# A change to a kernel

A Trainium2 kernel in raw Bass. Each change is traced through the code before it is run; then its result is given, and at the end why.

## The inputs

The reference program's inputs, by name, type and shape:

~~~text
x: float32 [128, 32, 512]
cond_512: float32 [128, 64]
L0_cond_weights: float32 [4, 32, 32, 3]
L0_cond_biases: float32 [4, 32]
L0_cond_mod_w: float32 [4, 32, 64]
L0_cond_mod_b: float32 [4, 32]
L0_ffn_W: float32 [512, 512]
L0_ffn_bias: float32 [512]
L0_ffn_A: float32 [16, 16, 512]
L0_ffn_Bf: float32 [16, 512, 16]
L0_ffn_coeffs: float32 [16]
L0_ffn_scales: float32 [16]
L1_cond_weights: float32 [4, 32, 32, 3]
L1_cond_biases: float32 [4, 32]
L1_cond_mod_w: float32 [4, 32, 64]
L1_cond_mod_b: float32 [4, 32]
L1_ffn_W_base: float32 [512, 512]
L1_ffn_b_base: float32 [512]
L1_ffn_W_router: float32 [8, 512]
L1_ffn_lora_A: float32 [8, 16, 512]
L1_ffn_lora_B: float32 [8, 512, 16]
L2_cond_weights: float32 [4, 32, 32, 3]
L2_cond_biases: float32 [4, 32]
L2_cond_mod_w: float32 [4, 32, 64]
L2_cond_mod_b: float32 [4, 32]
L2_ffn_gate: float32 [8, 16]
L2_ffn_kernel: float32 [512, 512]
L2_ffn_bias: float32 [512]
L2_ffn_lora_A: float32 [16, 32, 512]
L2_ffn_lora_B: float32 [16, 512, 32]
L2_ffn_lora_A_shared: float32 [32, 512]
L2_ffn_lora_B_shared: float32 [512, 32]
L3_cond_weights: float32 [4, 32, 32, 3]
L3_cond_biases: float32 [4, 32]
L3_cond_mod_w: float32 [4, 32, 64]
L3_cond_mod_b: float32 [4, 32]
L3_ffn_W_up: float32 [512, 512]
L3_ffn_gate_w: float32 [4, 512]
L3_ffn_expert_bias: float32 [4]
L3_ffn_lora_A: float32 [4, 8, 512]
L3_ffn_lora_B: float32 [4, 512, 8]
~~~

## The kernel

This version passes the check below. Parts that the changes do not touch are left out, as marked.

~~~python
from contextlib import ExitStack
import numpy as np
import concourse.bass as bass
from concourse import mybir
SAMPLES, CH, LEN = 128, 32, 512
LAYERS, CONVS, TAPS, STYLE = 4, 4, 3, 64
P = 128
ROWS = P // CH
GROUP = ROWS * ROWS
GROUPS = SAMPLES // GROUP
ITERS = GROUPS // 2
KB = LEN // P
HALO = LEN + 2
E1, R1 = 8, 16
R2 = 32
E3, R3 = 4, 8
SCALE = 1.0 / float(np.sqrt(CH * TAPS ** 2))
EPS = 1e-08
Z1 = E1 * R1 + 2 * E1
Z23 = 2 * R2
LORA1_SCALE = 2.0
LOWEST = -3.0e38
F32 = mybir.dt.float32
F32R = mybir.dt.float32r
PASSES = ((0, 0), (0, 1), (1, 0))
ALU = mybir.AluOpType
ACT = mybir.ActivationFunctionType
AX = mybir.AxisListType
T_A, T_A2, T_B, T_B2, T_S = 0, CONVS, CONVS + 1, CONVS + 2, CONVS + 4
T_E = T_S + 1
KINDS = T_E + 4
GF = 2 * ROWS
RAW, TAPS_V, GHOSTS = 2 * TAPS - 1, 2 * TAPS + 2, 2
PAIRS_V = ((3, 0), (1, 1), (5, -1))
PAD = 2
ON_ACT, ON_DVE = (0, 2), (1, 3)
DOWN = (
# ... lines 38 to 40 left out
DOWN_FACTORS = (0.125, 0.375)
def product_tiles(pe, banks, keep, l):
    for s, at, first, count in (*((t, CH * t, 0, TAPS) for t in range(TAPS)),
                                (TAPS, RAW * CH, TAPS - 1, 1), (TAPS + 1, (RAW + 1) * CH, 0, 1)):
        for d in range(ROWS):
            for r in range(ROWS):
                rows, c = slice(CH * r, CH * (r + 1)), (r + d) % ROWS
                last = pe.matmul(banks[r][CH * c:CH * (c + 1), at:at + count * CH], keep["up"][rows, l, s],
                                 keep["w2s"][rows, (r + c) % ROWS, first * CH:(first + count) * CH],
                                 start=(s == 0), stop=True, skip_group_check=True)
    return last
def conv0_tiles(pe, banks, keep, l):
    for t in range(TAPS):
        for d in range(ROWS):
            for r in range(ROWS):
                rows, c = slice(CH * r, CH * (r + 1)), (r + d) % ROWS
                last = pe.matmul(banks[r][CH * c:CH * (c + 1)], keep["cw"][rows, 0, l, t],
                                 keep["xs"][rows, (r + c) % ROWS, t:t + LEN],
                                 start=(t == 0), stop=(t == TAPS - 1), skip_group_check=True)
    return last
# ... lines 61 to 64 left out
    for i, (tap, count, parity, start, length, at) in enumerate(steps):
# ... lines 66 to 74 left out
def down_tiles(pe, banks, keep, l, u):
    for t in range(TAPS):
        for d in range(ROWS):
            for h in range(2):
                rows, c = slice(2 * CH * h, 2 * CH * (h + 1)), (2 * h + d) % ROWS
                a = (2 * u + h - c) % ROWS
                last = pe.matmul(banks[2 * u + h][CH * a:CH * (a + 1)], keep["down"][rows, l, t],
                                 keep["y2"][u][rows, c, t:t + LEN],
                                 start=(t == 0), stop=(t == TAPS - 1), skip_group_check=True)
    return last
def setup_program(nc, ctx, io, keep, scratch):
    def sb(name, shape, dt=F32):
        return ctx.enter_context(nc.sbuf_tensor(name, shape, dt))
    def sem(name):
        return ctx.enter_context(nc.semaphore(name))
    LK = LAYERS * CONVS
    GR = GROUPS * ROWS
# ... lines 92 to 99 left out
    SIDES = (0, 1, 3, 2, 2)
# ... lines 101 to 106 left out
    BIASES = LAYERS * 3 * 2 * GR
# ... lines 108 to 112 left out
    DN = LAYERS * TAPS * CH
# ... lines 114 to 125 left out
    a1, b1 = flat[:, 0:KB * P].rearrange("p (k n) -> p k n", k=KB), flat[:, KB * P:KB * P + LEN]
# ... lines 127 to 137 left out
    bank_a, bank_b = keep["bank_a"], keep["bank_b"]
# ... lines 139 to 148 left out
        sem(n) for n in ("mod_done", "mod_ready", "square_ready", "var_done", "var_ready",
                         "root_ready", "chain", "a_ready", "table_ready"))
    squares, sum_ready, blocks, pads_zero, up_ready, scale_ready, down_ready = (
        sem(n) for n in ("squares", "sum_ready", "blocks", "pads_zero", "up_ready", "scale_ready", "down_ready"))
    w2_out, w0_copied = sem("w2_out"), sem("w0_copied")
    bias_w_ready, bias_v_ready, bias_done, bias_copied = (
        sem(n) for n in ("bias_w_ready", "bias_v_ready", "bias_done", "bias_copied"))
    mix_done, b0_ready, w0_done, w0_ready, w2_done, w2_ready, gm_ready = (
        sem(n) for n in ("mix_done", "b0_ready", "w0_done", "w0_ready", "w2_done", "w2_ready", "gm_ready"))
    a2_done, b2_done, a2_hi, a2_lo, b2_hi, b2_lo = (
        sem(n) for n in ("a2_done", "b2_done", "a2_hi", "a2_lo", "b2_hi", "b2_lo"))
# ... lines 160 to 170 left out
    def column(kind, r):
        return table[:, 0, 0, kind, r:r + 1]
    with nc.Block() as block:
# ... lines 174 to 209 left out
        def _(act):
# ... lines 211 to 235 left out
            def products(n):
                act.wait_ge(keep["pr_done"], n + 1)
                if n:
                    act.wait_ge(keep["wv_ready"], n)
                for r in range(ROWS):
                    a.activation(raw_v[:, r, 1:RAW + 1].rearrange("p k o -> p (k o)"), bank_a[r][:, 0:RAW * CH],
                                 ACT.Copy).then_inc(keep["raw_ready"], 1)
                    a.activation(wv[:, r, TAPS_V:].rearrange("p k o -> p (k o)"),
                                 bank_a[r][:, RAW * CH:(RAW + GHOSTS) * CH], ACT.Copy).then_inc(keep["ghosts_ready"], 1)
            def evacuate_2(u):
                scale, bank = (T_A + 2, T_A2)[u], (bank_b, bank_a)[u]
                act.wait_ge(keep["c2_done"], u + 1)
                for r in ON_ACT:
                    a.activation(y2[u][:, r, 1:LEN + 1], bank[r][:], ACT.Identity, bias=column(T_B2 + u, r),
                                 scale=column(scale, r)).then_inc(keep["y2_act"], 1)
            products(0)
            for p in range(KB):
# ... lines 253 to 258 left out
                act.wait_ge(w0_done, p + 1)
                a.activation(w0_add[:, p], bank_a[p][:], ACT.Copy).then_inc(w0_copied, 1)
            act.wait_ge(bias_done, 1)
            for i in range(2):
                a.activation(bias_2[:, 2 * i:2 * i + 2].rearrange("p l k u f -> p (l k u f)"),
                             bank_a[i][:, 0:2 * 3 * 2 * GR], ACT.Copy).then_inc(bias_copied, 1)
            act.wait_ge(table_ready, 1)
            evacuate_2(0)
# ... lines 267 to 277 left out
            for name, raw, hi, *_ in small:
                act.wait_ge(loaded[name], 16 * (len(PASSES) if name == "b3" else 1))
                a.activation(hi, raw, ACT.Copy).then_inc(small_hi, 1)
            for h in range(2):
# ... lines 282 to 285 left out
        def _(pool):
            g = nc.gpsimd
            def scaled_weights(n):
                if n:
                    pool.wait_ge(keep["pr_done"], n)
                g.tensor_tensor(w2s[:], cw[:, 2, 0].rearrange("p t o -> p (t o)").unsqueeze(1)
                                .broadcast_to((P, ROWS, TAPS * CH)),
                                table[:, 0, 0, T_A + 1, ROWS * n:ROWS * (n + 1)].unsqueeze(2)
                                .broadcast_to((P, ROWS, TAPS * CH)), ALU.mult).then_inc(keep["w2s_ready"], 1)
            def scaled_input(n):
                for b in range(ROWS):
                    pool.wait_ge(keep["x_loaded"][b], 16 * (n + 1))
                    g.tensor_tensor(xs[:, b, 1:LEN + 1], keep["x_in"][:, b],
                                    column(T_S, ROWS * n + b).broadcast_to((P, LEN)),
                                    ALU.mult).then_inc(keep["xs_ready"], 1)
            def blurred(n):
                pool.wait_ge(keep["raw_ready"], ROWS * (n + 1))
                for i, (src, dst, at) in enumerate(((raw_v, sum_v[0], 1), (sum_v[0], sum_v[1], 1), (sum_v[1], wv, 0))):
                    if i:
                        pool.wait_ge(keep["v_sums"], 2 * n + i)
                    count = RAW + 1 + i
                    ins = g.tensor_tensor(dst[:, :, at:at + count].rearrange("p r k o -> p r (k o)"),
                                          src[:, :, 0:count].rearrange("p r k o -> p r (k o)"),
                                          src[:, :, 1:count + 1].rearrange("p r k o -> p r (k o)"), ALU.add)
                    ins.then_inc(keep["v_sums"] if i < 2 else keep["wv_ready"], 1)
            pool.wait_ge(loaded["cw"], 16)
            pool.wait_ge(scale_ready, 1)
# ... lines 313 to 341 left out
        def _(dve):
            v = nc.vector
            steps = 0
            def then(ins):
                nonlocal steps
                steps += 1
                ins.then_inc(chain, 1)
                dve.wait_ge(chain, steps)
            def wide(small_, n):
                return small_.unsqueeze(2).broadcast_to((P, small_.shape[1], n))
# ... lines 352 to 370 left out
            def m(k, side):
                return mod[:, :, k, side].rearrange("p l (i c) -> p i l c", i=ITERS)
            def m_v(k, u):
                return mod_v[:, :, k, u].rearrange("p l (i c) -> p i l c", i=ITERS)
            def d(side):
                return demod[:, :, side].rearrange("p l (i c) -> p i l c", i=ITERS)
            def bias(k):
                return conv_b[:, :, k].unsqueeze(1).unsqueeze(3).broadcast_to((P, ITERS, LAYERS, GF))
            S_SIDE = 0
# ... lines 380 to 432 left out
            def blocks_of(terms):
                out, (t0, f0), *rest = terms
                out = w_dn[:, :, out]
                if not rest:
                    v.tensor_copy(out, part_dn[:, :, t0, f0]).then_inc(blocks, 1)
                    return
                (t1, f1), *rest = rest
                ins = v.tensor_tensor(out, part_dn[:, :, t0, f0], part_dn[:, :, t1, f1], ALU.add)
                for t2, f2 in rest:
                    then(ins)
                    ins = v.tensor_tensor(out, out, part_dn[:, :, t2, f2], ALU.add)
                ins.then_inc(blocks, 1)
# ... lines 445 to 464 left out
            def evacuate_2(u):
                scale, bank = (T_A + 2, T_A2)[u], (bank_b, bank_a)[u]
                dve.wait_ge(keep["c2_done"], u + 1)
                for r in ON_DVE:
                    v.tensor_scalar(y2[u][:, r, 1:LEN + 1], bank[r][:], column(scale, r), column(T_B2 + u, r),
                                    ALU.mult, ALU.add).then_inc(keep["y2_dve"], 1)
                dve.wait_ge(keep["y2_dve"], 2 * u + 2)
                dve.wait_ge(keep["y2_act"], 2 * u + 2)
                ends = y2[u][:, :, 1:LEN + 1:LEN - 1]
                v.tensor_tensor(ends, ends, table[:, 0, 0, T_E + 2 * u:T_E + 2 * u + 2, 0:ROWS]
                                .rearrange("p e r -> p r e"), ALU.add).then_inc(keep["y2_ends"], 1)
# ... lines 476 to 495 left out
        def _(pe):
# ... lines 497 to 503 left out
            for l in range(LAYERS):
                for k in range(2):
                    for g in range(ROWS):
                        last = pe.matmul(mod_v_ps[CH * g:CH * (g + 1), l, k].rearrange("p u f -> p (u f)"),
                                         mod_w[:, CONVS * l + 2 + k], cond_v[:, g].rearrange("s u f -> s (u f)"),
                                         start=True, stop=True)
            last.then_inc(mod_done, 1)
            pe.wait_ge(sum_ready, 1)
            pe.wait_ge(square_ready, 1)
            for l in range(LAYERS):
                for i, k in enumerate(SIDES):
                    out = var_last_ps[:, l] if i == 4 else var_ps[:, l, i]
                    for r in range(ROWS):
                        rows = slice(CH * r, CH * (r + 1))
                        last = pe.matmul(out[rows], sq[rows, l, k, 0], mod_sq[rows, l, i], start=True, stop=True)
            last.then_inc(var_done, 1)
            pe.wait_ge(up_ready, 1)
            pe.wait_ge(keep["w2s_ready"], 1)
            pe.wait_ge(mod_ready, 3)
            product_tiles(pe, bank_a, keep, 0).then_inc(keep["pr_done"], 1)
            pe.wait_ge(keep["xs_ready"], ROWS)
            pe.wait_ge(pads_zero, 1)
# ... lines 526 to 528 left out
            pe.wait_ge(loaded["a0"], 16)
            pe.wait_ge(keep["raw_ready"], ROWS)
            pe.wait_ge(keep["ghosts_ready"], ROWS)
            for p in range(KB):
                for kk in range(2):
                    last = pe.matmul(bank_a[p][:], a0[:, kk, p * P:(p + 1) * P], b0[:, kk], start=(kk == 0), stop=(kk == 1))
                last.then_inc(w0_done, 1)
            pe.wait_ge(bias_w_ready, 1)
            pe.wait_ge(bias_v_ready, 1)
            pe.wait_ge(w0_copied, 2)
            for l in range(LAYERS):
                for kind in range(3):
                    at = (l % 2 * 3 + kind) * 2 * GR
                    for r in range(ROWS):
                        rows = slice(CH * r, CH * (r + 1))
                        last = pe.matmul(bank_a[l // 2][rows, at:at + 2 * GR], bias_w[rows, l, r % 2, kind],
                                         bias_v[rows, l].rearrange("p u f -> p (u f)"), start=True, stop=True)
            last.then_inc(bias_done, 1)
            pe.wait_ge(keep["y0_act"], 2)
            pe.wait_ge(keep["y0_dve"], 2)
# ... lines 549 to 551 left out
            pe.wait_ge(bias_copied, 2)
            conv2_tiles(pe, bank_a, keep, 1).then_inc(keep["c2_done"], 1)
            pe.wait_ge(loaded["as2"], 16)
            pe.wait_ge(loaded["bs2"], 16)
            pe.wait_ge(keep["y2_ends"], 1)
            for p in range(KB):
                pe.matmul(w2_ps[p][:], as2[:, p * P:(p + 1) * P], bs2[:], start=True, stop=True).then_inc(w2_done, 1)
            pe.wait_ge(keep["w2s_ready"], 2)
            pe.wait_ge(keep["y2_ends"], 2)
            product_tiles(pe, bank_a, keep, 0).then_inc(keep["pr_done"], 1)
            pe.wait_ge(gm_ready, 4)
            pe.wait_ge(loaded["a2"], 16)
            pe.wait_ge(loaded["b2"], 16)
            g2 = gmat[:].rearrange("p k b r -> p k (b r)")
            for banks, raw, done, added in ((b2_ps, b2, b2_done, 2), (a2_ps, a2, a2_done, KB)):
                pe.wait_ge(w2_ready, added)
                for h in range(2):
                    for kk in range(4):
                        last = pe.matmul(banks[h][:], g2[:, kk, h * P:(h + 1) * P], raw[:, kk],
                                         start=(kk == 0), stop=(kk == 3))
                    last.then_inc(done, 1)
            pe.wait_ge(down_ready, 1)
            pe.wait_ge(keep["raw_ready"], 2 * ROWS)
            pe.wait_ge(keep["ghosts_ready"], 2 * ROWS)
            for u in range(2):
                down_tiles(pe, bank_a, keep, 0, u).then_inc(keep["dn_done"], 1)
def main_program(nc, ctx, io, keep, scratch):
    def sb(name, shape, dt=F32):
        return ctx.enter_context(nc.sbuf_tensor(name, shape, dt))
    def sem(name):
        return ctx.enter_context(nc.semaphore(name))
    x_in = keep["x_in"]
    x = [keep["x0"], sb("x1", [P, ROWS, LEN])]
    xs, y0, w2s, raw_v, sum_v, wv = (keep[n] for n in ("xs", "y0", "w2s", "raw_v", "sum_v", "wv"))
    y2, y3 = keep["y2"], keep["y3"]
    y3t = [sb(f"y3t_{part}", [P, KB, GROUP * CH], F32R) for part in ("hi", "lo")]
    z_raw = sb("z_raw", [P, GROUP * CH])
    logits = sb("logits", [P, GROUP * CH])
    z_sum = sb("z_sum", [P, ROWS, Z23])
    z = sb("z", [P, ROWS, P])
    zt = [sb(f"zt_{part}", [P, GROUP * CH], F32R) for part in ("hi", "lo")]
    lg, r_a, r_b, oh, oh2, ex = (sb(n, [P, ROWS, E1]) for n in ("lg", "r_a", "r_b", "oh", "oh2", "ex"))
    m1, m2, ix, den = (sb(n, [P, ROWS]) for n in ("m1", "m2", "ix", "den"))
    w_raw, w_sum = keep["w_raw"], keep["w_sum"]
    w = [[sb(f"w{u}_{part}", [P, KB, LEN], F32R) for part in ("hi", "lo")] for u in range(2)]
    out_tiles = [sb(f"out_tile{u}", [P, LEN]) for u in range(2)]
    ident = keep["ident"]
    bank_a, bank_b = keep["bank_a"], keep["bank_b"]
    z_ps, logit_ps = bank_b[0], bank_b[1]
    zt_ps = logit_ps
    lin_ps = [bank_b[2], bank_b[3], bank_b[0], bank_b[1]]
    x_loaded = keep["x_loaded"]
    adapters_loaded = sem("adapters_loaded")
    w_raw_loaded, w_hi, w_lo, w_kept = (sem(n) for n in ("w_raw_loaded", "w_hi", "w_lo", "w_kept"))
    eff_done, w_sum_ready = sem("eff_done"), sem("w_sum_ready")
    w_loaded = [sem(f"w_loaded{u}") for u in range(2)]
    stored = [sem(f"stored{u}") for u in range(2)]
    xs_ready, xb_ready, c2_done, dn_done = (keep[n] for n in ("xs_ready", "xb_ready", "c2_done", "dn_done"))
    tr_done = sem("tr_done")
    c0_done, pr_done, w2s_ready, v_sums, wv_ready, raw_ready, ghosts_ready, y0_act, y0_dve = (
        keep[n] for n in ("c0_done", "pr_done", "w2s_ready", "v_sums", "wv_ready", "raw_ready", "ghosts_ready",
                          "y0_act", "y0_dve"))
    y2_act, y2_dve, y2_ends = (keep[n] for n in ("y2_act", "y2_dve", "y2_ends"))
    y3_act, y3_dve = sem("y3_act"), sem("y3_dve")
    y3t_hi, y3t_ready = sem("y3t_hi"), sem("y3t_ready")
    lin_done, x_ready = sem("lin_done"), sem("x_ready")
    z_done, z_raw_ready, z_turned, exp_in, exp_done, z_ready, zt_done, zt_hi, zt_ready, rchain = (
        sem(n) for n in ("z_done", "z_raw_ready", "z_turned", "exp_in", "exp_done", "z_ready", "zt_done", "zt_hi",
                         "zt_ready", "rchain"))
    STEP = 2 * LAYERS
    PHASES = ITERS * STEP
    EFF = (1, 4)
    def layer(n):
        return n % STEP // 2
    def group(n):
        return 2 * (n // STEP) + n % 2
    def tiles(n, t):
        return ROWS * n + t
    def evacuated(n, t=2):
        return 2 * n + t
    USES = 5
    def use(n):
        return USES * (n // STEP) + (0, 1, 2 + n % 2, 4)[layer(n)]
    MADE = [u for u in range(USES * ITERS) if u < USES or u % USES in (2, 3)]
    MADE_IN = {(0, 1, STEP - 5, STEP - 3, STEP - 2)[u % USES] + STEP * (u // USES): u for u in MADE}
    def made(u, t):
        return KB * MADE.index(u) + t
    def loads(u):
        return sum(1 for v in range(USES, u + 1) if v % 2 == u % 2 and v not in MADE)
    def before(n, layers):
        return sum(1 for i in range(n) if layer(i) in layers)
    def biased(n, t):
        return ROWS * before(n, (0, 1, 2)) + t
    def column(n, kind, r):
        at = ROWS * (n % 2) + r
        return keep["tab"][:, n // STEP, layer(n), kind, at:at + 1]
    def columns(n, kind):
        at = ROWS * (n % 2)
        return keep["tab"][:, n // STEP, layer(n), kind, at:at + ROWS]
    with nc.Block() as block:
        @block.sync
        def _(sp):
            def load_x(G):
                for b in range(ROWS):
                    sp.dma_start(x_in[:, b], io["x"][G][:, b]).then_inc(x_loaded[b], 16)
            def load_adapters(it):
                for g in range(2):
                    for j, (i_a, i_b) in enumerate(PASSES):
                        rows = slice(R2 * j, R2 * (j + 1))
                        sp.dma_start(keep["a2s"][rows, g].bitcast(F32),
                                     scratch["a2"][i_a][2 * it + g]).then_inc(adapters_loaded, 16)
                        sp.dma_start(keep["b2s"][rows, g].bitcast(F32),
                                     scratch["b2"][i_b][2 * it + g]).then_inc(adapters_loaded, 16)
            def load_raw(l):
                src = scratch["w2"] if l == 2 else io["w"][:, l]
                sp.dma_start(w_raw[:], src).then_inc(w_raw_loaded, 16)
            def keep_weights(u, l):
                sp.wait_ge(w_lo, made(u, KB))
                for i in range(2):
                    sp.dma_start(scratch["w"][i, l], w[u % 2][i][:].bitcast(F32)).then_inc(w_kept, 16)
            def load_weights(u, l):
                for i in range(2):
                    sp.dma_start(w[u % 2][i][:].bitcast(F32), scratch["w"][i, l]).then_inc(w_loaded[u % 2], 16)
# ... lines 675 to 678 left out
            load_raw(1)
            for n in range(1, PHASES + 1):
                l, it = layer(n), n // STEP
                if n % STEP < 2 and n + 1 < PHASES:
                    if n % 2 == 0:
                        sp.wait_ge(xb_ready, biased(n, ROWS))
                        load_x(group(n) + 1)
                    elif group(n) + 1 < GROUPS:
                        sp.wait_ge(xb_ready, biased(n, ROWS))
                        load_x(group(n) + 1)
                if n < 2:
                    keep_weights(1, 1)
                    load_raw(2)
                if n == STEP - 3:
                    sp.wait_ge(w_sum_ready, 2 * KB)
                    load_raw(3)
# ... lines 695 to 700 left out
                if n % STEP == STEP - 1 and it + 1 < ITERS:
                    sp.wait_ge(lin_done, tiles(n - 1, 0))
                    sp.wait_ge(w_kept, 32 * 3)
                    load_weights(USES * (it + 1), 0)
                if n % STEP == 1 and 0 < it < ITERS:
                    sp.wait_ge(lin_done, tiles(n - 1, 0))
                    load_weights(USES * it + 1, 1)
                if n % STEP == STEP - 2 and 0 < it:
                    sp.wait_ge(lin_done, tiles(n - 1, 0))
                    load_weights(USES * it + 4, 3)
                m = n - 1
                if m >= 0 and layer(m) == LAYERS - 1:
                    for b in range(ROWS):
                        sp.wait_ge(x_ready, tiles(m, b + 1))
                        sp.dma_start(io["out"][group(m)][:, b], out_tiles[b % 2][:]).then_inc(stored[b % 2], 16)
            for u in range(2):
                sp.wait_ge(stored[u], 16 * GROUPS * 2)
        @block.gpsimd
        def _(pool):
            g_ = nc.gpsimd
            def scaled_weights(n):
                pool.wait_ge(pr_done, n)
                g_.tensor_tensor(w2s[:], keep["cw"][:, 2, layer(n)].rearrange("p t o -> p (t o)").unsqueeze(1)
                                 .broadcast_to((P, ROWS, TAPS * CH)),
                                 columns(n, T_A + 1).unsqueeze(2).broadcast_to((P, ROWS, TAPS * CH)),
                                 ALU.mult).then_inc(w2s_ready, 1)
            def blurred(n):
                pool.wait_ge(raw_ready, tiles(n, ROWS))
                chain_ = ((raw_v, sum_v[0], 1), (sum_v[0], sum_v[1], 1), (sum_v[1], wv, 0))
                for i, (src, dst, at) in enumerate(chain_):
                    if i:
                        pool.wait_ge(v_sums, 2 * n + i)
                    count = RAW + 1 + i
                    ins = g_.tensor_tensor(dst[:, :, at:at + count].rearrange("p r k o -> p r (k o)"),
                                           src[:, :, 0:count].rearrange("p r k o -> p r (k o)"),
                                           src[:, :, 1:count + 1].rearrange("p r k o -> p r (k o)"), ALU.add)
                    ins.then_inc(v_sums if i < 2 else wv_ready, 1)
            for n in range(1, PHASES):
                l, g = layer(n), n % 2
                src = x[g] if l else x_in
                for b in range(ROWS if n > 1 else 0):
                    if l:
                        pool.wait_ge(x_ready, tiles(n - 2, b + 1))
                    else:
                        pool.wait_ge(x_loaded[b], 16 * (group(n) + 1))
# ... lines 746 to 755 left out
                if l < LAYERS - 1:
                    for b in range(ROWS):
                        if l == 0 and n >= 2:
                            pool.wait_ge(x_ready, tiles(n - 2, b + 1))
                        nc.gpsimd.tensor_tensor(x[g][:, b], src[:, b], keep["ob"][:, l], ALU.add).then_inc(xb_ready, 1)
                if n + 1 < PHASES:
# ... lines 762 to 764 left out
        def _(act):
            a = nc.scalar
            def evacuate_0(n):
                act.wait_ge(c0_done, n + 1)
                for r in ON_ACT:
                    a.activation(y0[:, r, PAD:PAD + LEN], bank_b[r][:], ACT.Identity, bias=column(n, T_B, r), scale=column(n, T_A, r)).then_inc(y0_act, 1)
            def evacuate_2(n, u):
                scale, bank = (T_A + 2, T_A2)[u], (bank_b, bank_a)[u]
                act.wait_ge(c2_done, 2 * n + u + 1)
                for r in ON_ACT:
                    a.activation(y2[u][:, r, 1:LEN + 1], bank[r][:], ACT.Identity, bias=column(n, T_B2 + u, r), scale=column(n, scale, r)).then_inc(y2_act, 1)
            def evacuate_3(n):
                for u in range(2):
                    act.wait_ge(dn_done, 2 * n + u + 1)
                    r = ON_ACT[u]
                    a.activation(y3[:, r], bank_a[r][:], ACT.Identity, bias=keep["cb3"][:, layer(n):layer(n) + 1], scale=column(n, T_A + 3, r)).then_inc(y3_act, 1)
            def products(n):
                act.wait_ge(pr_done, n + 1)
                act.wait_ge(wv_ready, n)
                for r in range(ROWS):
                    a.activation(raw_v[:, r, 1:RAW + 1].rearrange("p k o -> p (k o)"), bank_a[r][:, 0:RAW * CH],
                                 ACT.Copy).then_inc(raw_ready, 1)
                    a.activation(wv[:, r, TAPS_V:].rearrange("p k o -> p (k o)"),
                                 bank_a[r][:, RAW * CH:(RAW + GHOSTS) * CH], ACT.Copy).then_inc(ghosts_ready, 1)
            def turned(m):
                for k in range(KB):
                    act.wait_ge(tr_done, tiles(m, k + 1))
                    a.activation(y3t[0][:, k], bank_a[k][:], ACT.Copy).then_inc(y3t_hi, 1)
            def adapter(m):
                l = layer(m)
                if l in (1, 3):
                    act.wait_ge(z_done, before(m, (1, 3)) + 1)
                if l == 1:
                    a.activation(z_raw[:], z_ps[:], ACT.Copy)
                    a.activation(logits[0:2 * E1], logit_ps[0:2 * E1], ACT.Copy).then_inc(z_raw_ready, 1)
                elif l == 3:
                    a.activation(z_raw[:], z_ps[:], ACT.Copy).then_inc(z_raw_ready, 1)
            def exponentials(m):
                if layer(m) == 1:
                    act.wait_ge(exp_in, before(m, (1,)) + 1)
                    a.activation(ex[:], r_a[:], ACT.Exp).then_inc(exp_done, 1)
            def adapter_turned(m):
                if layer(m) in (1, 3):
                    rows = E1 * R1 if layer(m) == 1 else len(PASSES) * E3 * R3
                    act.wait_ge(zt_done, before(m, (1, 3)) + 1)
                    a.activation(zt[0][0:rows], zt_ps[0:rows], ACT.Copy).then_inc(zt_hi, 1)
            def weights_hi(u):
                raw = w_raw
                if u % USES in (2, 3):
                    raw = w_sum
                    act.wait_ge(w_sum_ready, KB * (2 * (u // USES) + u % USES - 1))
                    act.wait_ge(lin_done, tiles(STEP * (u // USES) + 2 * (u % USES - 1), 0))
                    if u < USES:
                        act.wait_ge(w_kept, 32 * (u - 1))
                else:
                    if u:
                        act.wait_ge(w_raw_loaded, 16 * (u - (u == 4)))
                    if u == 4:
                        act.wait_ge(lin_done, tiles(STEP - 3, 0))
                for k in range(KB):
                    a.activation(w[u % 2][0][:, k], raw[:, k], ACT.Copy).then_inc(w_hi, 1)
            evacuate_3(0)
            weights_hi(0)
            for n in range(1, PHASES + 1):
                m, convolve = n - 1, n < PHASES
                if convolve:
                    evacuate_0(n)
# ... lines 832 to 836 left out
                exponentials(m)
                if n + 1 < PHASES:
                    products(n + 1)
                adapter_turned(m)
# ... lines 841 to 844 left out
        @block.vector
        def _(dve):
            v = nc.vector
            steps = 0
            def then(ins):
                nonlocal steps
                steps += 1
                ins.then_inc(rchain, 1)
                dve.wait_ge(rchain, steps)
            def evacuate_0(n):
                dve.wait_ge(c0_done, n + 1)
                for r in ON_DVE:
                    v.tensor_scalar(y0[:, r, PAD:PAD + LEN], bank_b[r][:], column(n, T_A, r), column(n, T_B, r),
                                    ALU.mult, ALU.add).then_inc(y0_dve, 1)
            def evacuate_2(n, u):
                scale, bank = (T_A + 2, T_A2)[u], (bank_b, bank_a)[u]
                dve.wait_ge(c2_done, 2 * n + u + 1)
                for r in ON_DVE:
                    v.tensor_scalar(y2[u][:, r, 1:LEN + 1], bank[r][:], column(n, scale, r), column(n, T_B2 + u, r),
                                    ALU.mult, ALU.add).then_inc(y2_dve, 1)
                dve.wait_ge(y2_dve, tiles(n, 2 * u + 2))
                dve.wait_ge(y2_act, tiles(n, 2 * u + 2))
                ends = y2[u][:, :, 1:LEN + 1:LEN - 1]
                at = ROWS * (n % 2)
                v.tensor_tensor(ends, ends, keep["tab"][:, n // STEP, layer(n), T_E + 2 * u:T_E + 2 * u + 2, at:at + ROWS]
                                .rearrange("p e r -> p r e"), ALU.add).then_inc(y2_ends, 1)
            def evacuate_3(n):
                for u in range(2):
                    dve.wait_ge(dn_done, 2 * n + u + 1)
                    r = ON_DVE[u]
                    v.tensor_scalar(y3[:, r], bank_a[r][:], column(n, T_A + 3, r), keep["cb3"][:, layer(n):layer(n) + 1],
                                    ALU.mult, ALU.add).then_inc(y3_dve, 1)
            def turned(m):
                for k in range(KB):
                    dve.wait_ge(y3t_hi, tiles(m, k + 1))
                    v.tensor_tensor(y3t[1][:, k], bank_a[k][:], y3t[0][:, k].bitcast(F32),
                                    ALU.subtract).then_inc(y3t_ready, 1)
            def residual(m, b):
                l, g = layer(m), m % 2
                dve.wait_ge(lin_done, tiles(m, b + 1))
                if l < LAYERS - 1:
                    dve.wait_ge(xb_ready, biased(m, b + 1))
                    result = x[g][:, b]
                else:
                    result = out_tiles[b % 2][:]
                    if group(m) or b >= 2:
                        dve.wait_ge(stored[b % 2], 16 * (2 * group(m) + b // 2))
                v.tensor_tensor(result, lin_ps[b][:], x[g][:, b], ALU.add).then_inc(x_ready, 1)
            def wide(small, e):
                return small[:].unsqueeze(2).broadcast_to((P, ROWS, e))
            def best(scores, e, mask, top):
                iota = keep["iota"][:, 0:e].unsqueeze(1).broadcast_to((P, ROWS, e))
                then(v.tensor_reduce(top[:], scores, AX.X, ALU.max))
                then(v.tensor_tensor(r_b[:, :, 0:e], scores, wide(top, e), ALU.is_equal))
                then(v.tensor_tensor(r_b[:, :, 0:e], r_b[:, :, 0:e], iota, ALU.mult))
                then(v.tensor_reduce(ix[:], r_b[:, :, 0:e], AX.X, ALU.min))
                then(v.tensor_tensor(mask[:, :, 0:e], wide(ix, e), iota, ALU.is_equal))
            def gated(m):
                l = layer(m)
                if l not in (1, 3):
                    return
                e, r = (E1, R1) if l == 1 else (E3, R3)
                dve.wait_ge(z_turned, before(m, (1, 3)) + 1)
                if l == 1:
                    parts = logit_ps[:].rearrange("p (t c) -> p t c", c=P)
                    then(v.tensor_copy(lg[:], parts[:, :, 0:e]))
                    then(v.tensor_tensor(lg[:], lg[:], parts[:, :, e:2 * e], ALU.add))
                else:
                    parts = z_ps[:].rearrange("p (t c) -> p t c", c=P)
                    then(v.tensor_copy(z_sum[:], parts[:, :, 0:Z23]))
                    then(v.tensor_tensor(z_sum[:], z_sum[:], parts[:, :, Z23:2 * Z23], ALU.add))
                    then(v.tensor_tensor(lg[:, :, 0:e], z_sum[:, :, e * r:e * r + e],
                                         keep["eb3"][:].unsqueeze(1).broadcast_to((P, ROWS, e)), ALU.add))
                best(lg[:, :, 0:e], e, oh, m1)
                if l == 1:
                    v.tensor_tensor(r_a[:], lg[:], wide(m1, e), ALU.subtract).then_inc(exp_in, 1)
                    then(v.scalar_tensor_tensor(out=lg[:], in0=oh[:], scalar=LOWEST, in1=lg[:],
                                                op0=ALU.mult, op1=ALU.add))
                    best(lg[:], e, oh2, m2)
# ... lines 924 to 928 left out
                    then(v.scalar_tensor_tensor(out=oh[:], in0=oh[:], scalar=LORA1_SCALE, in1=wide(den, e),
                                                op0=ALU.mult, op1=ALU.mult))
                copies = 1 if l == 1 else len(PASSES)
                for t in range(ROWS):
                    low = z_ps[:, P * t:P * t + e * r] if l == 1 else z_sum[:, t, 0:e * r]
                    ins = v.tensor_tensor(
                        z[:, t, 0:copies * e * r].rearrange("p (c e r) -> p c e r", c=copies, r=r),
# ... lines 936 to 938 left out
                ins.then_inc(z_ready, 1)
            def effective(m, half):
                if m % STEP not in EFF:
                    return
                e = 2 * (m // STEP) + EFF.index(m % STEP)
                dve.wait_ge(w_raw_loaded, 16 * (2 if m < STEP else 4))
                if e:
                    u = USES * ((e - 1) // 2) + 2 + (e - 1) % 2
                    dve.wait_ge(w_lo, made(u, KB))
                for k in (2 * half, 2 * half + 1):
                    dve.wait_ge(eff_done, KB * e + k + 1)
                    v.tensor_tensor(w_sum[:, k], bank_b[k][:], w_raw[:, k], ALU.add).then_inc(w_sum_ready, 1)
            def adapter_turned(m):
                l = layer(m)
                if l in (1, 3):
                    rows = slice(0, E1 * R1) if l == 1 else slice(2 * E3 * R3, 3 * E3 * R3)
                    dve.wait_ge(zt_hi, before(m, (1, 3)) + 1)
                    v.tensor_tensor(zt[1 if l == 1 else 0][rows], zt_ps[rows], zt[0][rows].bitcast(F32),
                                    ALU.subtract).then_inc(zt_ready, 1)
            evacuate_3(0)
            v.memset(logits[:], 0.0)
            for n in range(1, PHASES + 1):
                m, convolve = n - 1, n < PHASES
                if convolve:
                    evacuate_0(n)
                turned(m)
                plain = layer(m) in (0, 2)
                if convolve:
                    evacuate_2(n, 0)
# ... lines 968 to 983 left out
        def _(pe):
            def conv0(n):
                if n >= 2:
                    pe.wait_ge(x_ready, tiles(n - 2, ROWS))
                    if (n - 2) % STEP in EFF:
                        pe.wait_ge(w_sum_ready, summed(n - 2) + KB)
                pe.wait_ge(xs_ready, tiles(n, ROWS))
                conv0_tiles(pe, bank_b, keep, layer(n)).then_inc(c0_done, 1)
            def products(n):
                pe.wait_ge(w2s_ready, n + 1)
                pe.wait_ge(y2_ends, 2 * n)
                product_tiles(pe, bank_a, keep, layer(n)).then_inc(pr_done, 1)
            def conv2(n, u):
                if u == 0:
                    pe.wait_ge(y0_act, evacuated(n))
                    pe.wait_ge(y0_dve, evacuated(n))
                    pe.wait_ge(wv_ready, n + 1)
                    pe.wait_ge(ghosts_ready, tiles(n, ROWS))
                elif n:
                    pe.wait_ge(y3t_ready, tiles(n - 1, KB))
                conv2_tiles(pe, (bank_b, bank_a)[u], keep, u).then_inc(c2_done, 1)
            def down(n, u):
                pe.wait_ge(y2_ends, 2 * n + 2)
                if n + 1 < PHASES:
                    pe.wait_ge(raw_ready, tiles(n + 1, ROWS))
                    pe.wait_ge(ghosts_ready, tiles(n + 1, ROWS))
                down_tiles(pe, bank_a, keep, layer(n), u).then_inc(dn_done, 1)
            def turn(m):
                pe.wait_ge(y3_act, evacuated(m))
                pe.wait_ge(y3_dve, evacuated(m))
                for k in range(KB):
                    for b in range(ROWS):
                        ins = pe.transpose(bank_a[k][:, P * b:P * (b + 1)], y3[:, b, P * k:P * (k + 1)], ident[:])
                    ins.then_inc(tr_done, 1)
            def adapter(m, convolve):
                l = layer(m)
                if l not in (1, 3):
                    return
                pe.wait_ge(y3t_ready, tiles(m, KB))
                if convolve:
                    pe.wait_ge(y2_ends, 2 * (m + 1) + 1)
                else:
                    pe.wait_ge(x_ready, tiles(m - 1, ROWS))
                if l == 1:
                    for k in range(KB):
                        for i, (ai, yi) in enumerate(PASSES):
                            pe.matmul(z_ps[:], keep["a1"][ai][:, k], y3t[yi][:, k],
                                      start=(k == 0 and i == 0), stop=(k == KB - 1 and i == 2))
                ps, columns, weights_ = (logit_ps, 2 * E1, keep["r1"]) if l == 1 else (z_ps, 2 * Z23, keep["a3"])
                for k in range(KB):
                    for yi in range(2):
                        ins = pe.matmul(ps[0:columns], weights_[:, k], y3t[yi][:, k],
                                        start=(k == 0 and yi == 0), stop=(k == KB - 1 and yi == 1))
                ins.then_inc(z_done, 1)
            def effective(m, half):
                if m % STEP not in EFF:
                    return
                g = EFF.index(m % STEP)
                pe.wait_ge(adapters_loaded, 192 * (m // STEP + 1))
                if half:
                    pe.wait_ge(x_ready, tiles(m, 2))
                for k in (2 * half, 2 * half + 1):
                    pe.matmul(bank_b[k][:], keep["a2s"][:, g, P * k:P * (k + 1)], keep["b2s"][:, g],
                              start=True, stop=True).then_inc(eff_done, 1)
            def to_tokens(m):
                l = layer(m)
                if l not in (1, 3):
                    return
                pe.wait_ge(z_raw_ready, before(m, (1, 3)) + 1)
                for t in range(ROWS):
                    tokens = slice(P * t, P * (t + 1))
                    ins = pe.transpose(z_ps[:, tokens], z_raw[:, tokens], ident[:])
                    if l == 1:
                        ins = pe.transpose(logit_ps[:, tokens], logits[:, tokens], ident[:])
                ins.then_inc(z_turned, 1)
            def adapter_turn(m):
                l = layer(m)
                if l not in (1, 3):
                    return
                rows = E1 * R1 if l == 1 else len(PASSES) * E3 * R3
                pe.wait_ge(z_ready, before(m, (1, 3)) + 1)
                for t in range(ROWS):
                    ins = pe.transpose(zt_ps[0:rows, P * t:P * (t + 1)], z[:, t, 0:rows], ident[:])
                ins.then_inc(zt_done, 1)
            def base(m, b):
                l = layer(m)
                for k in range(KB):
                    for i, (yi, wi) in enumerate(PASSES):
                        ins = pe.matmul(lin_ps[b][:], y3t[yi][:, k, P * b:P * (b + 1)], w[use(m) % 2][wi][:, k],
                                        start=(k == 0 and i == 0), stop=(k == KB - 1 and i == 2 and l in (0, 2)))
                if l in (0, 2):
                    ins.then_inc(lin_done, 1)
            def adapted(m, b):
                l = layer(m)
                if l not in (1, 3):
                    return
                tokens = slice(P * b, P * (b + 1))
                if l == 1:
                    for i, (zi, bi) in enumerate(PASSES):
                        ins = pe.matmul(lin_ps[b][:], zt[zi][:, tokens], keep["b1"][bi][:], start=False, stop=(i == 2))
                else:
                    ins = pe.matmul(lin_ps[b][:], zt[0][0:len(PASSES) * E3 * R3, tokens], keep["b3s"][:],
                                    start=False, stop=True)
                ins.then_inc(lin_done, 1)
            def weights(m, convolve):
                if convolve:
                    pe.wait_ge(y2_ends, 2 * (m + 1) + 1)
                u = use(m)
                if u in MADE:
                    pe.wait_ge(w_lo, made(u, KB))
                else:
                    pe.wait_ge(w_loaded[u % 2], 32 * loads(u))
            def linear_back(m):
                adapter_turn(m)
                base(m, 2)
                pe.wait_ge(zt_ready, before(m, (1, 3)) + 1)
                for b in range(3):
                    adapted(m, b)
                base(m, 3)
                adapted(m, 3)
            def summed(m):
                return KB * (2 * (m // STEP) + EFF.index(m % STEP))
            for n in range(1, PHASES + 1):
                m, convolve = n - 1, n < PHASES
                adapts = layer(m) in (1, 3)
                if convolve:
                    conv0(n)
                turn(m)
                if convolve:
                    conv2(n, 0)
                    conv2(n, 1)
                if adapts:
                    adapter(m, convolve)
                pe.wait_ge(y3t_ready, tiles(m, KB))
                weights(m, convolve)
                base(m, 0)
                effective(m, 0)
                if adapts:
                    to_tokens(m)
                    base(m, 1)
                if n + 1 < PHASES:
                    products(n + 1)
                if adapts:
                    linear_back(m)
                else:
                    base(m, 1)
                    if m % STEP in EFF:
                        pe.wait_ge(w_sum_ready, summed(m) + 2)
                    base(m, 2)
                    base(m, 3)
                    effective(m, 1)
                if convolve:
                    down(n, 0)
                    down(n, 1)
def build(nc, io):
    with ExitStack() as ctx:
        def sb(name, shape, dt=F32):
            return ctx.enter_context(nc.sbuf_tensor(name, shape, dt))
        def pair(name, shape):
            return [sb(f"{name}_{part}", shape, F32R) for part in ("hi", "lo")]
        def ksem(name):
            return ctx.enter_context(nc.semaphore(name))
        keep = {
            **{n: ksem(n) for n in ("xs_ready", "c0_done", "pr_done", "w2s_ready", "v_sums", "wv_ready", "raw_ready",
                                    "ghosts_ready", "y0_act", "y0_dve", "c2_done", "dn_done", "xb_ready",
                                    "y2_act", "y2_dve", "y2_ends")},
            "a2_out": [ksem(f"a2_out{i}") for i in range(4)],
            "bank_a": [ctx.enter_context(nc.psum_tensor(f"bank_a{r}", [P, LEN], F32)) for r in range(ROWS)],
            "bank_b": [ctx.enter_context(nc.psum_tensor(f"bank_b{r}", [P, LEN], F32)) for r in range(ROWS)],
            "y2": [sb(f"y2_{u}", [P, ROWS, HALO]) for u in range(2)],
            "y3": sb("y3", [P, ROWS, LEN]),
            "x0": sb("x0", [P, ROWS, LEN]),
            "w_raw": sb("w_raw", [P, KB, LEN]),
            "w_sum": sb("w_sum", [P, KB, LEN]),
            "xs": sb("xs", [P, ROWS, HALO]),
            "y0": sb("y0", [P, ROWS, LEN + 2 * PAD]),
            "w2s": sb("w2s", [P, ROWS, TAPS * CH]),
            "raw_v": sb("raw_v", [P, ROWS, RAW + 2, CH]),
            "sum_v": [sb(f"sum{i}_v", [P, ROWS, RAW + 2 + i, CH]) for i in (1, 2)],
            "wv": sb("wv", [P, ROWS, TAPS_V + GHOSTS, CH]),
            "x_in": sb("x_in", [P, ROWS, LEN]),
            "x_loaded": [ctx.enter_context(nc.semaphore(f"x_loaded{b}")) for b in range(ROWS)],
            "cw": sb("cw", [P, CONVS, LAYERS, TAPS, CH]),
            "tab": sb("tab", [P, ITERS, LAYERS, KINDS, GF]),
            "up": sb("w_up", [P, LAYERS, TAPS + GHOSTS, CH]),
            "down": sb("w_down", [P, LAYERS, TAPS, CH]),
            "ob": sb("ob", [P, 3, LEN]),
            "ident": sb("ident", [P, P]),
            "iota": sb("iota", [P, 8]),
            "a1": pair("a1", [P, KB, P]),
            "r1": sb("r1", [P, KB, 2 * E1], F32R),
            "b1": pair("b1", [P, LEN]),
            "a2s": sb("a2s", [len(PASSES) * R2, 2, LEN], F32R),
            "b2s": sb("b2s", [len(PASSES) * R2, 2, LEN], F32R),
# ... lines 1178 to 1182 left out
        scratch = {
            "w": nc.dram_tensor("w_scratch", [2, LAYERS, P, KB, LEN], F32).ap(),
            "w2": nc.dram_tensor("w2_scratch", [P, KB, LEN], F32).ap(),
            "a2": nc.dram_tensor("a2_scratch", [2, 8, R2, LEN], F32).ap(),
            "b2": nc.dram_tensor("b2_scratch", [2, 8, R2, LEN], F32).ap(),
# ... lines 1188 to 1192 left out
def host_layout(i):
    c = np.ascontiguousarray
    def rows(a):
        return c(a.reshape((KB, P) + a.shape[1:]).swapaxes(0, 1))
    def rep(a):
        return c(np.tile(a, (ROWS,) + (1,) * (a.ndim - 1)))
    def every(a):
        return c(np.tile(a[None], (P,) + (1,) * a.ndim))
# ... lines 1201 to 1207 left out
    at = np.arange(ROWS)
# ... lines 1209 to 1220 left out
    return {k: c(a) for k, a in {
# ... lines 1222 to 1234 left out
        "iota": np.tile(np.arange(8, dtype=np.float32) - 8.0, (P, 1)),
# ... lines 1236 to 1240 left out
        "delta": np.tile(np.eye(R2, dtype=np.float32), (ROWS, 1)),
# ... lines 1242 to 1248 left out
def kernel(**inputs):
    import concourse.bacc as bacc
    from concourse.bass_utils import run_bass_kernel_spmd
    arrays = host_layout({k: np.asarray(v) for k, v in inputs.items()})
    nc = bacc.Bacc("TRN2", target_bir_lowering=False, num_devices=1)
    io = {k: nc.dram_tensor(f"in_{k}", a.shape, mybir.dt.from_np(a.dtype), kind="ExternalInput").ap()
          for k, a in arrays.items()}
    io["out"] = nc.dram_tensor("out_x", arrays["x"].shape, F32, kind="ExternalOutput").ap()
    build(nc, io)
    r = run_bass_kernel_spmd(nc, [{f"in_{k}": a for k, a in arrays.items()}], core_ids=[0])
    y = r.results[0]["out_x"].reshape(GROUPS, ROWS, CH, ROWS, LEN)
    return np.ascontiguousarray(y.transpose(0, 1, 3, 2, 4)).reshape(SAMPLES, CH, LEN)
~~~

## The check

Each version is built for the chip and then run in the instruction-level simulator with its race detector on. The run must end, and the outputs must be finite and agree with the reference within bounds. A version can fail by a data race, a semaphore race, a deadlock, NaN or inf, wrong values, a read of memory that it has not written, or a refusal by the build. The simulator fills memory that was never written with NaN and refuses most reads of bytes that still belong to an earlier tile.

## Change 1, to the kernel above

~~~diff
--- before.py
+++ after.py
@@ -598,7 +598,7 @@
     ident = keep["ident"]
     bank_a, bank_b = keep["bank_a"], keep["bank_b"]
     z_ps, logit_ps = bank_b[0], bank_b[1]
-    zt_ps = logit_ps
+    zt_ps = bank_a[3]
     lin_ps = [bank_b[2], bank_b[3], bank_b[0], bank_b[1]]
     x_loaded = keep["x_loaded"]
     adapters_loaded = sem("adapters_loaded")
@@ -607,7 +607,7 @@
     w_loaded = [sem(f"w_loaded{u}") for u in range(2)]
     stored = [sem(f"stored{u}") for u in range(2)]
     xs_ready, xb_ready, c2_done, dn_done = (keep[n] for n in ("xs_ready", "xb_ready", "c2_done", "dn_done"))
-    tr_done = sem("tr_done")
+    tr_done, half_done = sem("tr_done"), sem("half_done")
     c0_done, pr_done, w2s_ready, v_sums, wv_ready, raw_ready, ghosts_ready, y0_act, y0_dve = (
         keep[n] for n in ("c0_done", "pr_done", "w2s_ready", "v_sums", "wv_ready", "raw_ready", "ghosts_ready",
                           "y0_act", "y0_dve"))
@@ -881,7 +881,7 @@
                                     ALU.subtract).then_inc(y3t_ready, 1)
             def residual(m, b):
                 l, g = layer(m), m % 2
-                dve.wait_ge(lin_done, tiles(m, b + 1))
+                dve.wait_ge(lin_done, tiles(m, b + 1 if l in (1, 3) else b // 2 * 2 + 2))
                 if l < LAYERS - 1:
                     dve.wait_ge(xb_ready, biased(m, b + 1))
                     result = x[g][:, b]
@@ -1062,17 +1062,28 @@
                     return
                 rows = E1 * R1 if l == 1 else len(PASSES) * E3 * R3
                 pe.wait_ge(z_ready, before(m, (1, 3)) + 1)
+                if m + 2 < PHASES:
+                    pe.wait_ge(raw_ready, tiles(m + 2, ROWS))
+                    pe.wait_ge(ghosts_ready, tiles(m + 2, ROWS))
                 for t in range(ROWS):
                     ins = pe.transpose(zt_ps[0:rows, P * t:P * (t + 1)], z[:, t, 0:rows], ident[:])
                 ins.then_inc(zt_done, 1)
-            def base(m, b):
-                l = layer(m)
+            def base(m, pair, swap):
+                HALF = P // 2
+                last = swap == 1 and layer(m) in (0, 2)
+                if swap:
+                    pe.wait_ge(half_done, ROWS * m + 2 * (pair + 1))
                 for k in range(KB):
                     for i, (yi, wi) in enumerate(PASSES):
-                        ins = pe.matmul(lin_ps[b][:], y3t[yi][:, k, P * b:P * (b + 1)], w[use(m) % 2][wi][:, k],
-                                        start=(k == 0 and i == 0), stop=(k == KB - 1 and i == 2 and l in (0, 2)))
-                if l in (0, 2):
-                    ins.then_inc(lin_done, 1)
+                        for h in range(2):
+                            b, rows = 2 * pair + (h + swap) % 2, slice(HALF * h, HALF * (h + 1))
+                            ins = pe.matmul(lin_ps[b][:], y3t[yi][rows, k, P * b:P * (b + 1)],
+                                            w[use(m) % 2][wi][rows, k], start=(swap == 0 and k == 0 and i == 0),
+                                            stop=(last and k == KB - 1 and i == 2), skip_group_check=True)
+                            if not swap and k == KB - 1 and i == 2:
+                                ins.then_inc(half_done, 1)
+                            if last and k == KB - 1 and i == 2:
+                                ins.then_inc(lin_done, 1)
             def adapted(m, b):
                 l = layer(m)
                 if l not in (1, 3):
@@ -1080,10 +1091,11 @@
                 tokens = slice(P * b, P * (b + 1))
                 if l == 1:
                     for i, (zi, bi) in enumerate(PASSES):
-                        ins = pe.matmul(lin_ps[b][:], zt[zi][:, tokens], keep["b1"][bi][:], start=False, stop=(i == 2))
+                        ins = pe.matmul(lin_ps[b][:], zt[zi][:, tokens], keep["b1"][bi][:], start=False, stop=(i == 2),
+                                        skip_group_check=True)
                 else:
                     ins = pe.matmul(lin_ps[b][:], zt[0][0:len(PASSES) * E3 * R3, tokens], keep["b3s"][:],
-                                    start=False, stop=True)
+                                    start=False, stop=True, skip_group_check=True)
                 ins.then_inc(lin_done, 1)
             def weights(m, convolve):
                 if convolve:
@@ -1094,13 +1106,15 @@
                 else:
                     pe.wait_ge(w_loaded[u % 2], 32 * loads(u))
             def linear_back(m):
+                base(m, 0, 1)
                 adapter_turn(m)
-                base(m, 2)
+                base(m, 1, 0)
                 pe.wait_ge(zt_ready, before(m, (1, 3)) + 1)
-                for b in range(3):
+                for b in range(2):
                     adapted(m, b)
-                base(m, 3)
-                adapted(m, 3)
+                base(m, 1, 1)
+                for b in (2, 3):
+                    adapted(m, b)
             def summed(m):
                 return KB * (2 * (m // STEP) + EFF.index(m % STEP))
             for n in range(1, PHASES + 1):
@@ -1116,21 +1130,22 @@
                     adapter(m, convolve)
                 pe.wait_ge(y3t_ready, tiles(m, KB))
                 weights(m, convolve)
-                base(m, 0)
+                base(m, 0, 0)
                 effective(m, 0)
                 if adapts:
                     to_tokens(m)
-                    base(m, 1)
+                elif m % STEP not in EFF:
+                    base(m, 1, 0)
                 if n + 1 < PHASES:
                     products(n + 1)
                 if adapts:
                     linear_back(m)
                 else:
-                    base(m, 1)
+                    base(m, 0, 1)
                     if m % STEP in EFF:
                         pe.wait_ge(w_sum_ready, summed(m) + 2)
-                    base(m, 2)
-                    base(m, 3)
+                        base(m, 1, 0)
+                    base(m, 1, 1)
                     effective(m, 1)
                 if convolve:
                     down(n, 0)
~~~

### Trace

1. Hunks in order.
 - `zt_ps = bank_a[3]` moves the turned adapter tile out of `bank_b[1]`.
 - A new semaphore `half_done` is created.
 - `residual` waits for `lin_done` at `tiles(m, b // 2 * 2 + 2)` in layers 0 and 2, and at `b + 1` in layers 1 and 3.
 - `adapter_turn` gains waits on `raw_ready` and `ghosts_ready` for phase m+2.
 - `base(m, pair, swap)` replaces `base(m, b)`, with 64-row halves into two banks.
 - `adapted` gains `skip_group_check=True`.
 - `linear_back` and the main PE loop are reordered.

2. Constants: GROUPS = 8, ITERS = 4, STEP = 8, PHASES = 32, ROWS = KB = 4. `lin_ps` is bank_b[2], [3], [0], [1], so pair 0 uses bank_b[2], [3] and pair 1 uses bank_b[0], [1]. EFF = (1, 4) names phases of layers 0 and 2, so an adapting phase is never an EFF phase.

3. Does each bank receive the whole contraction once? Pair 0, swap 0: h=0 gives b=0 with rows 0..63, and h=1 gives b=1 with rows 64..127. Swap 1: h=0 gives b=1 with rows 0..63, and h=1 gives b=0 with rows 64..127. Both operands are sliced by the same `rows`, at start partition 0 or 64, and the token columns follow b. Four values of k and three passes run in each swap, so the sums are complete.

4. Does a start flag destroy a partial sum? `start=(swap == 0 and k == 0 and i == 0)` fires once per bank, because h=0 and h=1 address different banks. The Trainium skill's PSUM page says the flag clears bits over one bank and the written quadrants only. Swap 1 and `adapted` use start False, so they add. Between the swaps `products` writes bank_a, `to_tokens` writes bank_b[0] and [1] while only pair 0 is open, and `effective(m, 0)` writes bank_b[0] and [1] before pair 1 starts. No open sum is overwritten.

5. Can two row tiles write one bank at once? Within a swap the halves go to different banks. Between swaps the bank changes row half; the skill's PSUM page warns that this needs synchronization. `pe.wait_ge(half_done, ROWS * m + 2 * (pair + 1))` sits there.
 Counts: phase 0 pair 0 brings 2 and waits 2; pair 1 brings 4 and waits 4. Phase 17 waits 70 and 72; phase 31 waits 126 and 128. Every phase runs pair 0 swap 0 before pair 1 swap 0, in all three branches. Where pair 1 swap 0 is issued before pair 0 swap 1, extra increments only follow the two needed ones. The tensor engine page states that matmuls complete in program order, so the count identifies them. This closes.

6. Another row-height change: `adapted` uses 128 rows in layer 1 and 96 in layer 3, after 64-row tiles in the same bank. Those rows overlap both halves of the array, and matmuls are in program order; the skill's collision statement concerns different row tiles of one tiling mode. For `adapted(0)` and `adapted(1)` there is also a `zt_ready` wait between. For `adapted(2)` and `adapted(3)` there is no wait. The Trainium skill does not say more about mixed heights, so a small residue remains.

7. Does `lin_done` still mean the same? In layers 0 and 2, swap 1 increments for both halves, b=1 first and then b=0. `residual` for b=0 and b=1 both wait for 4m+2, and b=2 and 3 for 4m+4. The reversed order is therefore harmless. In layers 1 and 3 `adapted` still runs 0, 1, 2, 3, one increment each. Four per phase remains, and waits such as `tiles(n - 1, 0)` still follow the last read of the weights.

8. Are pair 1's banks free when `base(m, 1, 0)` is issued earlier? In a plain, non-EFF phase, `weights` waits for `y2_ends` at 2(m+1)+1, which follows the evacuation of all bank_b by both engines. In an EFF phase, `w_sum_ready` at `summed(m) + 2` covers the DVE reads of bank_b[0] and [1]. In adapting phases, `base(m, 1, 0)` follows `z_ready`; `gated` reads `logit_ps` and `z_ps` before that increment. Since zt no longer lives in bank_b[1], writing it before `zt_ready` is safe.

9. Is bank_a[3] free for `zt_ps`? For m = 1..29 adapting, `products(m+2)` last wrote it, and the two new waits require all four Act copies of both pieces. Act issues `products(n + 1)` immediately before `adapter_turned(m)`, so the waits do not form a cycle with zt. Afterwards DVE waits `zt_hi` and PE waits `zt_ready` before reaching `down_tiles`, so both reads end before the bank is rewritten.

10. The tail, m = 30 (layer 3, n = 31): `n + 1 < PHASES` is false, so `products` is absent, along with its wait `y2_ends, 2 * n`. Also `m + 2 < PHASES` is false. bank_a[3] then holds `conv2(31, 1)`, and `weights` waited only for 63, the first half. What orders the transpose behind the readers of the second half?
 Only `z_ready` remains. If DVE issues `evacuate_2(n, 1)` before `gated(m)`, that function waits on its own `y2_dve` and on `y2_act`, so `z_ready` covers both engines. The lines holding that order in the vector block are left out. Nothing printed places `gated` first, and the `convolve` block shown begins with the evacuation. This is conditional, not an established fault.

11. m = 31: no convolution. bank_a[3] was last written by `turn(31)`, and `y3t_ready` at `tiles(31, 4)` was awaited before `base`. bank_b[2] and [3] are covered by `x_ready, tiles(m - 1, ROWS)` in `adapter`. Closed.

12. Can the later `lin_done` deadlock DVE? In plain phases `residual(m, 0)` now needs base pair 0 swap 1, which is issued after `products(n + 1)`. That waits for `y2_ends` at 2(n+1), hence DVE's `evacuate_2(n, 1)`. A residual placed before that evacuation would form a cycle; the DVE order is again in the left-out lines. With the evacuation first, the chain evacuate, products, swap 1, residual moves forward. In EFF phases `base(m, 0, 1)` precedes the `w_sum_ready` wait, so residuals 0 and 1 are free before `effective(m, 1)` needs x_ready 4m+2. Pool's printed `x_ready` waits reach only `tiles(n - 2, b + 1)`, so they add no cycle.

13. Operand legality: F32R halves start at partitions 0 and 64, and the output is 512 fp32 columns, one bank. Existing `down_tiles` already uses 64-row halves, in plain F32. Interleaved groups carry `skip_group_check=True`, and so does `adapted`.

14. Weighing: arithmetic, flags and counts hold for first, middle and last phases. The riskiest access is the zt transpose into bank_a[3]; ordinary phases close it by the `raw_ready` and `ghosts_ready` waits, and the tail by `z_ready` if DVE evacuates first. A possible deadlock in step 12 and a possible race in step 10 both depend on the unseen DVE order. The forecast is a pass, with moderate doubt.

Verdict before the run: it passes the check (chance of passing: 68 in 100).

### Result

The version passed the check. It also gave the right result on a Trainium2 chip.

## Why change 1 passed

A near version failed with a data race:

~~~text
PsumBankConflict: PSUM bank conflict (core 0): PE WRITE(bank_b3) and the earlier PE WRITE(bank_b3) both use PSUM bank 7, partitions 0-31, and nothing orders them: the earlier instruction is PE instruction #820 and engine PE is only synchronized with PE instructions through #740. PSUM collision: two Tensor Engine matmuls from different row tiles (stationary operands at SBUF partitions 64 and 0, tiling mode 64x128) write the same PSUM bank quadrant (partitions 0-127 and 0-127) without ordering. The PE array runs different row tiles of one tiling mode concurrently; on trn2 this is NRT error 1004 (PSUM_COLLISION) at 4 or more fp32 columns per matmul and silently wrong sums at 1-2 columns.
[cut]
~~~

From that version to this one (the hunks that bear on the fault; 5 others are left out):

~~~diff
--- before.py
+++ after.py
@@ -608,5 +608,5 @@
     stored = [sem(f"stored{u}") for u in range(2)]
     xs_ready, xb_ready, c2_done, dn_done = (keep[n] for n in ("xs_ready", "xb_ready", "c2_done", "dn_done"))
-    tr_done = sem("tr_done")
+    tr_done, half_done = sem("tr_done"), sem("half_done")
     c0_done, pr_done, w2s_ready, v_sums, wv_ready, raw_ready, ghosts_ready, y0_act, y0_dve = (
         keep[n] for n in ("c0_done", "pr_done", "w2s_ready", "v_sums", "wv_ready", "raw_ready", "ghosts_ready",
@@ -1072,4 +1072,6 @@
                 HALF = P // 2
                 last = swap == 1 and layer(m) in (0, 2)
+                if swap:
+                    pe.wait_ge(half_done, ROWS * m + 2 * (pair + 1))
                 for k in range(KB):
                     for i, (yi, wi) in enumerate(PASSES):
@@ -1079,6 +1081,8 @@
                                             w[use(m) % 2][wi][rows, k], start=(swap == 0 and k == 0 and i == 0),
                                             stop=(last and k == KB - 1 and i == 2), skip_group_check=True)
-                if last:
-                    ins.then_inc(lin_done, 2)
+                            if not swap and k == KB - 1 and i == 2:
+                                ins.then_inc(half_done, 1)
+                            if last and k == KB - 1 and i == 2:
+                                ins.then_inc(lin_done, 1)
             def adapted(m, b):
                 l = layer(m)
~~~

The riskiest point is the second half of `base`. In swap 0, `lin_ps[1]` (`bank_b[3]`) gets its `slice(HALF * h, HALF * (h + 1))` from rows 64..127; in swap 1 the same bank gets rows 0..63. Those are different row tiles of one 64-row mode.

The message and the Trainium skill's PSUM page give the same rule: different row tiles must not write one bank quadrant at the same time, and software must order them. Program order on PE does not do this.

`pe.wait_ge(half_done, ROWS * m + 2 * (pair + 1))` orders them, fed by the `half_done` increment on the last swap-0 matmul of each bank. Within one swap the two halves go to different banks.

The near version had neither the semaphore, the increment nor the wait. Its message names `bank_b3` twice, stationary partitions 64 and 0, with PE synchronized only through #740 when the earlier write is #820. That pattern fits b=1, swap 0 then swap 1, likely in an early phase. The reordering around it puts other work between the swaps, except for pair 1 in an EFF phase, where swap 1 follows swap 0 directly; in every case the detector takes only the wait as ordering the writes.

The trace in hindsight. The forecast was right. Step 5 decided it: it asked whether two row tiles meet in one bank and closed that with the `half_done` wait. Its counts recompute: 2 and 4, 70 and 72, 126 and 128.

Step 14's "riskiest access is the zt transpose into bank_a[3]" is a ranking that the near run does not support: what failed there was the row-tile pair of step 5.

Steps 10 and 12 rested on left-out vector lines. The passing run shows no race at m = 30 and no deadlock from the later `lin_done`. It also shows the checker accepting the mixed heights of step 6; the chip run gave the right result, without proving that case in general.

To carry over. When a contraction is split into row halves that alternate between PSUM banks, check for each bank that a semaphore carried by its last matmul of the first row tile, or by a later matmul, is awaited before the first matmul of the other row tile, or that an explicit drain on PE stands there. PE issue order alone does not order them.
